# A change to a kernel

A Trainium2 kernel in raw Bass. Each change is traced through the code before it is run; then its result is given, and at the end why.

## The inputs

From the reference program:

~~~python
kernel_name = 'mk_decoder_preln_d1_seqx_r4_39f440'
~~~

The reference program's inputs, by name, type and shape:

~~~text
x: float32 [16, 128, 256]
ctx_1024: float32 [16, 128, 256]
L0_attn_W_qkv: float32 [256, 768]
L0_attn_W_proj: float32 [256, 256]
L0_attn_b_proj: float32 [256]
L0_attn_lambda_q1: float32 [8]
L0_attn_lambda_k1: float32 [8]
L0_attn_lambda_q2: float32 [8]
L0_attn_lambda_k2: float32 [8]
L0_attn_subln_w: float32 [16]
L0_xattn_Wq: float32 [256, 256]
L0_xattn_bq: float32 [256]
L0_xattn_Wk: float32 [256, 256]
L0_xattn_bk: float32 [256]
L0_xattn_Wv: float32 [256, 256]
L0_xattn_bv: float32 [256]
L0_xattn_Wf: float32 [256, 256]
L0_xattn_bf: float32 [256]
L0_ffn_router_w: float32 [256, 16]
L0_ffn_expert_bias: float32 [16]
L0_ffn_shared_w1: float32 [1, 256, 1024]
L0_ffn_shared_w2: float32 [1, 256, 1024]
L0_ffn_shared_w3: float32 [1, 1024, 256]
L0_ffn_routed_w1: float32 [16, 256, 256]
L0_ffn_routed_w2: float32 [16, 256, 256]
L0_ffn_routed_w3: float32 [16, 256, 256]
~~~

## The kernel

This version passes the check below. Parts that the changes do not touch are left out, as marked.

~~~python
from contextlib import ExitStack
import numpy as np
import concourse.bass as bass
from concourse import mybir
ALU = mybir.AluOpType
ACT = mybir.ActivationFunctionType
F32 = mybir.dt.float32
BF16 = mybir.dt.bfloat16
I32 = mybir.dt.int32
U32 = mybir.dt.uint32
AX_X = mybir.AxisListType.X
ds = bass.ds
P = 128
NB, D = 16, 256
T = NB * P
KT = D // P
H, HD = 16, 8
VD = 2 * HD
VP = 32
LAMBDA_INIT = 0.8 - 0.6 * float(np.exp(-0.3 * 12))
EPS = 1e-5
FLT_MAX = float(np.finfo(np.float32).max)
SQ_MAX = (FLT_MAX / VD) ** 0.5 * (1 - 2.0 ** -20)
SUM_MAX = FLT_MAX / VD ** 2
TEMPERATURE = 8.0
NE, RH, SH = 16, 256, 1024
NT = 2 * T // P + NE
ZT, EL = 4, 4
CB = 4
NC = NB // CB
CT = CB * P
PAIRS = [(0, 0), (1, 1), (0, 2), (1, 0), (2, 0), (0, 1)]
Q_RUNS = [(0, 0, 2), (2, 0, 3), (5, 0, 1)]
K_RUNS = [(0, 0, 3), (3, 0, 1), (4, 0, 2)]
HU = H // 2
MU = 2 * HU
MG = P // 2
FETCHES = 2 * (len(Q_RUNS) + len(K_RUNS))
STORES = 3
UNITS, LEAD = 3, 3
STEPS = 2 * NB
KQ = len(PAIRS) * HD
KM = KQ + 3
FS = SH // P
class Own:
    def __init__(self, eng, sem):
        self.eng, self.sem, self.n = eng, sem, 0
    def mark(self, ins):
        ins.then_inc(self.sem, 1)
        self.n += 1
    def settle(self):
        self.eng.wait_ge(self.sem, self.n)
def decoder_layer(nc, x, ctx_1024, W_qkv, W_proj, b_proj, lq1, lk1, lq2, lk2, subln_w,
# ... lines 54 to 56 left out
    with es:
        def sb(name, shape, dt=F32, stack=es):
            return stack.enter_context(nc.sbuf_tensor(name, shape, dt))
        def sem(name):
            return es.enter_context(nc.semaphore(name))
        ps = es.enter_context(nc.psum_tensor("ps", [P, 8, 512], F32))
        X = sb("X", [P, NB, D])
        ident = sb("ident", [P, P])
# ... lines 65 to 67 left out
        minus_half = sb("minus_half", [P, 64])
        bq_c = sb("bq_c", [P, KT])
        bk_c = sb("bk_c", [P, KT])
        sub_c = sb("sub_c", [P, 1])
        lam = sb("lam", [P, 4, HD])
        lw = sb("lw", [P, 8])
        neg_lam = sb("neg_lam", [P, 1])
        class Norm:
            def __init__(self, name, alloc, bank):
                self.st = alloc("st" + name, [P, CB, 6])
                self.mv = alloc("mv" + name, [P, CB, 2])
# ... lines 79 to 88 left out
        norm = Norm("", sb, 0)
        xT = norm.xT
        p2 = ExitStack()
        Wp = sb("Wp", [P, 2, D], F32, p2)
        WT = {n: sb("WT" + n, [P, KT, D], F32, p2) for n in ("q", "k", "v", "f")}
        Cx = sb("Cx", [P, NB, D], F32, p2)
        bp_b = sb("bp_b", [P, D], F32, p2)
        bv_b = sb("bv_b", [P, D], F32, p2)
        bf_b = sb("bf_b", [P, D], F32, p2)
        zero = sb("zero", [P, D], F32, p2)
        fits = sb("fits", [P, CB * 16], F32, p2)
# ... lines 100 to 106 left out
        Wraw = sb("Wraw", [P, 4, KT, D], F32, p1)
# ... lines 108 to 113 left out
        OT = sb("OT", [P, 2, 512], F32, s2)
# ... lines 115 to 124 left out
        def wt(name, shape):
            return wts.enter_context(nc.sbuf_tensor(name, shape, F32, side="right"))
# ... lines 127 to 129 left out
        XN = wt("XN", [P, NB, D])
# ... lines 131 to 134 left out
        s3 = ExitStack()
        On = sb("On", [P, CB * 16, VD], F32, s3)
        oT = sb("oT", [P, CB, 2, P], F32, s3)
        xc = sb("xc", [P, CB, D], F32, s3)
        cT = sb("cT", [P, KT, CT], F32, s3)
        qT = sb("qT", [P, KT, CT], F32, s3)
        kT = sb("kT", [P, KT, CT], F32, s3)
        vp = sb("vp", [P, CB, D], F32, s3)
        nm = sb("nm", [P, CB], F32, s3)
        den = sb("den", [P, CB], F32, s3)
        pr_ = sb("pr_", [P, CB, P], F32, s3)
        pT = sb("pT", [P, CB, P], F32, s3)
        coT = sb("coT", [P, CB, KT * P], F32, s3)
        fo = xc
        s3.close()
        p2.close()
# ... lines 151 to 165 left out
        both = sb("both", [P, NB, NE], F32, sr)
        before = sb("before", [P, NB + 1, NE], F32, sr)
        back = sb("back", [P, NE], F32, sr)
        ones = sb("ones", [P, P], F32, sr)
        earlier = sb("earlier", [P, P], F32, sr)
# ... lines 171 to 188 left out
        V = Own(nc.vector, sem("vector_order"))
        G = Own(nc.gpsimd, sem("gpsimd_order"))
        x_in = [sem(f"x_in{c}") for c in range(NC)]
        W_in, later_in, ctx_in = sem("W_qkv_in"), sem("later_in"), sem("ctx_in")
# ... lines 193 to 201 left out
        m_put = [sem(f"max_put{q}") for q in range(4)]
        s_done, exped, pv_done, o_turned, inverted, weighed, combined = (
            sem(n) for n in ("s_done", "exped", "pv_done", "o_turned", "inverted", "weighed", "combined"))
        wt_turned, wt_put, lam_summed, lam_exped, lam_made, wp_made = (
            sem(n) for n in ("wt_turned", "wt_put", "lam_summed", "lam_exped", "lam_made", "wp_made"))
        o_clipped, o_squared, o_summed, o_eps, o_scaled, bp_added, o_normed = (
            sem(n) for n in ("o_clipped", "o_squared", "o_summed", "o_eps", "o_scaled", "bp_added", "o_normed"))
        ctx_copied, ctx_turned, cT_put, keys_made, kT_put, vals_made, vp_put, o_made = (
            sem(n) for n in ("ctx_copied", "ctx_turned", "cT_put", "keys_made", "kT_put", "vals_made", "vp_put", "o_made"))
        x_added, ctx_added, q_made, qT_put, s_made, nm_made, p_exped, p_normed, p_turned, pT_put = (
            sem(n) for n in ("x_added", "ctx_added", "q_made", "qT_put", "s_made", "nm_made", "p_exped", "p_normed",
                             "p_turned", "pT_put"))
        co_made, coT_put, f_made, fo_put, gelued, x_done = (
            sem(n) for n in ("co_made", "coT_put", "f_made", "fo_put", "gelued", "x_done"))
        zeroed, xT_stored, XN_put = sem("x_slots_zeroed"), sem("xT_stored"), sem("XN_put")
        logits_made, logits_put, sigmoided = sem("logits_made"), sem("logits_put"), sem("sigmoided")
        xT_in = [sem(f"xT_in{c}") for c in range(NC)]
# ... lines 219 to 230 left out
        LATER = 16 * (2 + 3 + 4 + 16 + 4)
        def rows(t, c):
            return t[:, c * CB:(c + 1) * CB, :]
        def batch(s):
            return s // (2 * CB) * CB + s % CB
        def parts_of(q, part):
            return mpart[:, q, 0:6 * HU].rearrange("p (m i a h) -> p i a m h", m=2, i=3, a=2)[:, part, :, :, :]
        def attn_of(c):
            return Ob[:, c * CB:(c + 1) * CB, :, :, :, :].rearrange("p b a k i d -> p (b a k i) d")
        def wide2(v):
            return v[:, :].unsqueeze(1).to_broadcast([P, 2, D])
        def wide(v):
            return v[:, :].unsqueeze(1).to_broadcast([P, NB, NE])
        def per_token(v):
            return v.unsqueeze(2).to_broadcast([P, NB, NE])
        def flat(v):
            return v[:, :, :].rearrange("p j e -> p (j e)")
        def tensor_program():
            t = nc.tensor
            def turn(N, n):
                for j in range(CB):
                    t.wait_ge(N.normed, CB * n + j + 1)
                    if n and j == 0:
                        t.wait_ge(N.put, 2 * n)
                    for k in range(KT):
                        lo = (j % 2 * KT + k) * P
                        r = t.transpose(ps[:, N.bank + j // 2, lo:lo + P], N.xn[:, j, k * P:(k + 1) * P], ident[:, :])
                    if j % 2:
                        r.then_inc(N.turned, 1)
            def qkv(c):
                t.wait_ge(norm.put, 2 * (c + 1))
                for f in range(4):
                    if c:
                        t.wait_ge(rests, 4 * (c - 1) + f + 1)
                    for k in range(KT):
                        r = t.matmul(ps[:, 2 + f, :], Wqk[:, k, f, :, :].rearrange("p d m -> p (d m)"), xT[:, k, :],
                                     start=(k == 0), stop=(k == KT - 1))
                    r.then_inc(qk_made, 1)
                for j in range(CB):
                    if c or j >= 2:
                        t.wait_ge(vt_put, CB * c + j - 1)
                    for k in range(KT):
                        r = t.matmul(ps[:, 6 + j % 2, 0:D], xT[:, k, j * P:(j + 1) * P], Wqkv[:, k, 2 * D:3 * D],
                                     start=(k == 0), stop=(k == KT - 1))
                    r.then_inc(v_made, 1)
            def scores(s, a):
                u, lo, n = s // CB % UNITS, s % CB * P, 2 * s + a
                if a == 0:
                    t.wait_ge(packed[u], 16 * FETCHES * (s // CB // UNITS + 1))
                if n >= 2:
                    t.wait_ge(maxed, n - 1)
                for h in range(4):
                    for m in range(2):
                        at = slice(MG * m, MG * m + KQ)
                        r = t.matmul(ps[:, 2 * a + m, h * P:(h + 1) * P], Qp[u][at, 4 * a + h, lo:lo + P],
                                     Kp[u][at, 4 * a + h, lo:lo + P], start=True, stop=True, tile_position=(MG * m, 0))
                r.then_inc(scored, 1)
            def turn_max(s):
                t.wait_ge(parted, s + 1)
                if s:
                    t.wait_ge(m_copied, s)
                t.transpose(ps[:, 7, 0:P // 2].bitcast(BF16), mpart[:, s % 4, :], identb[:, :]).then_inc(m_turned, 1)
# ... lines 293 to 312 left out
                                 prob[:, n:n + 2, h * P:(h + 1) * P],
                                 start=True, stop=True, tile_position=(0, VP * h))
                r.then_inc(pv_done, 1)
            def turn_weights():
                t.wait_ge(later_in, LATER)
                for i in range(4):
                    if i == 3:
                        t.wait_ge(wt_put, 3)
                    for e in range(KT):
                        for k in range(KT):
                            r = t.transpose(ps[:, 4 + i % 3, k * D + e * P:k * D + (e + 1) * P],
                                            Wraw[:, i, e, k * P:(k + 1) * P], ident[:, :])
                    r.then_inc(wt_turned, 1)
                t.wait_ge(wt_put, 4)
            def turn_context(c):
                t.wait_ge(ctx_copied, c + 1)
                for j in range(CB):
                    for k in range(KT):
                        lo = (j % 2 * KT + k) * P
                        r = t.transpose(ps[:, 6 + j // 2, lo:lo + P], xc[:, j, k * P:(k + 1) * P], ident[:, :])
                    if j % 2:
                        r.then_inc(ctx_turned, 1)
            def project_keys(c):
                t.wait_ge(cT_put, 2 * (c + 1))
                for e in range(KT):
                    for k in range(KT):
                        r = t.matmul(ps[:, 2 + e, :], WT["k"][:, k, e * P:(e + 1) * P], cT[:, k, :],
                                     start=(k == 0), stop=(k == KT - 1))
                    r.then_inc(keys_made, 1)
            def project_queries(c):
                t.wait_ge(norm.put, 2 * (NC + c + 1))
                if c:
                    t.wait_ge(fo_put, 2 * c)
                for e in range(KT):
                    for k in range(KT):
                        r = t.matmul(ps[:, 4 + e, :], WT["q"][:, k, e * P:(e + 1) * P], xT[:, k, :],
                                     start=(k == 0), stop=(k == KT - 1))
                    r.then_inc(q_made, 1)
            def project_values(c):
                t.wait_ge(kT_put, 2 * (c + 1))
                for j in range(CB):
                    for k in range(KT):
                        r = t.matmul(ps[:, 2 + j // 2, j % 2 * D:(j % 2 + 1) * D], cT[:, k, j * P:(j + 1) * P],
                                     WT["v"][:, k, :], start=(k == 0), stop=(k == KT - 1))
                    if j % 2:
                        r.then_inc(vals_made, 1)
            def project_o(c):
                t.wait_ge(vp_put, 2 * (c + 1))
                t.wait_ge(o_normed, c + 1)
                for j in range(CB):
                    for a in range(2):
                        r = t.matmul(ps[:, 2 + j // 2, j % 2 * D:(j % 2 + 1) * D], oT[:, j, a, :], Wp[:, a, :],
                                     start=(a == 0), stop=(a == 1))
                    if j % 2:
                        r.then_inc(o_made, 1)
            def route_logits(c, bank):
                t.wait_ge(norm3.put, 2 * (c + 1))
                for j in range(CB):
                    for k in range(KT):
                        r = t.matmul(ps[:, bank, j * NE:(j + 1) * NE], norm3.xT[:, k, j * P:(j + 1) * P], Wr[:, k, :],
                                     start=(k == 0), stop=(k == KT - 1))
                r.then_inc(logits_made, 1)
            def cross(c):
                more, route = c < NC - 1, c > 0
                if more:
                    turn_context(c + 1)
                    t.wait_ge(x_added, 2 * (c + 1))
                    project_keys(c + 1)
                if c:
                    t.wait_ge(p_exped, c)
                turn(norm, NC + c)
                project_queries(c)
                if route:
                    turn(norm3, c - 1)
                t.wait_ge(qT_put, 2 * (c + 1))
                t.wait_ge(kT_put, 2 * (c + 1))
                for j in range(CB):
                    for k in range(KT):
                        r = t.matmul(ps[:, 0, j * P:(j + 1) * P], qT[:, k, j * P:(j + 1) * P],
                                     kT[:, k, j * P:(j + 1) * P], start=(k == 0), stop=(k == KT - 1))
                r.then_inc(s_made, 1)
                if route:
                    route_logits(c - 1, 1)
                if more:
                    project_values(c + 1)
                for j in range(CB):
                    t.wait_ge(p_normed, CB * c + j + 1)
                    r = t.transpose(ps[:, 4, j * P:(j + 1) * P], pr_[:, j, :], ident[:, :])
                r.then_inc(p_turned, 1)
                t.wait_ge(pT_put, c + 1)
                t.wait_ge(vp_put, 2 * (c + 1))
                for j in range(CB):
                    for e in range(KT):
                        lo = (j % 2 * KT + e) * P
                        r = t.matmul(ps[:, 6 + j // 2, lo:lo + P], vp[:, j, e * P:(e + 1) * P], pT[:, j, :],
                                     start=True, stop=True)
                    if j % 2:
                        r.then_inc(co_made, 1)
                t.wait_ge(coT_put, 2 * (c + 1))
                for j in range(CB):
                    for k in range(KT):
                        r = t.matmul(ps[:, 4 + j // 2, j % 2 * D:(j % 2 + 1) * D], coT[:, j, k * P:(k + 1) * P],
                                     WT["f"][:, k, :], start=(k == 0), stop=(k == KT - 1))
                    if j % 2:
                        r.then_inc(f_made, 1)
                if more:
                    project_o(c + 1)
            def shared_up(c, f):
                n = FS * c + f
                if f == 0:
                    t.wait_ge(xT_in[c], 16)
                if n >= 2:
                    t.wait_ge(gated, n - 1)
                for w, bank in ((W1s, 2 * (f % 2)), (W2s, 2 * (f % 2) + 1)):
                    for k in range(KT):
                        r = t.matmul(ps[:, bank, :], w[:, k, f * P:(f + 1) * P], xTs[c % 2][:, k, :],
                                     start=(k == 0), stop=(k == KT - 1))
                r.then_inc(up_made, 1)
# ... lines 431 to 490 left out
            for j in range(LEAD):
                for a in range(2):
                    scores(j, a)
                if j == 0:
                    turn_weights()
                if j >= 1:
                    t.wait_ge(identb_made, 1)
                    turn_max(j - 1)
# ... lines 499 to 515 left out
            project_values(0)
            t.wait_ge(wp_made, 1)
            project_o(0)
            t.wait_ge(router_in, 32)
            for c in range(NC):
                cross(c)
            t.wait_ge(shared_in, 48)
            t.wait_ge(fo_put, 2 * NC)
            t.wait_ge(p_exped, NC)
            shared_up(0, 0)
            shared_up(0, 1)
            t.wait_ge(coT_put, 2 * NC)
            turn(norm3, NC - 1)
            shared_up(0, 2)
            route_logits(NC - 1, 5)
# ... lines 531 to 565 left out
        def vector_program():
# ... lines 567 to 598 left out
            def split(c):
                if c < NC - 1:
                    v.wait_ge(x_in[c + 1], 16)
                    stats(norm, c + 1, c + 1)
                for f in range(4):
                    n = 4 * c + f
                    v.wait_ge(firsts, n + 1)
                    if n >= 2:
                        v.wait_ge(thirds, n - 1)
                    v.tensor_tensor(rest[:, f % 2, :], ps[:, 2 + f, :], part[:, 0, f, :], ALU.subtract).then_inc(rests, 1)
                    v.wait_ge(rests, n + 1)
                    if c and f == 0:
                        v.wait_ge(parts_stored, 16 * STORES * c)
                    v.tensor_copy(part[:, 1, f, :], rest[:, f % 2, :]).then_inc(seconds, 1)
                    if c < NC - 1 and f == 1:
                        normalize(norm, c + 1, c + 1)
            def max_of(s, a):
                if a == 0 and s >= 4:
                    v.wait_ge(parted, s - 3)
                v.wait_ge(scored, 2 * s + a + 1)
                v.tensor_reduce(nmax[:, s % 4, a, :, :], ps[:, 2 * a:2 * a + 2, :].rearrange("p m (h t) -> p m h t", h=4),
                                AX_X, ALU.max, negate=True).then_inc(maxed, 1)
# ... lines 621 to 625 left out
            def invert(s):
                v.wait_ge(o_turned, s + 1)
                v.reciprocal(rden[:, s % 2, :, :],
                             OT[:, s % 2, :].rearrange("p (a k d) -> p a k d", a=4, k=4)[:, :, :, VD]).then_inc(inverted, 1)
            def prepare_weights():
                v.wait_ge(later_in, LATER)
                for i in range(2):
                    r = v.tensor_tensor(lam[:, 2 * i, :], lam[:, 2 * i, :], lam[:, 2 * i + 1, :], ALU.mult)
                V.mark(r)
                V.settle()
                for i in range(2):
                    r = v.tensor_reduce(lw[:, i:i + 1], lam[:, 2 * i, :], AX_X, ALU.add)
                r.then_inc(lam_summed, 1)
                v.wait_ge(lam_exped, 1)
                V.mark(v.tensor_tensor(lw[:, 4:5], lw[:, 3:4], lw[:, 2:3], ALU.subtract))
                V.settle()
                v.tensor_scalar(neg_lam[:, :], lw[:, 4:5], -LAMBDA_INIT, None, ALU.add).then_inc(lam_made, 1)
                v.tensor_scalar(Wp[:, :, :], Wp[:, :, :], sub_c[:, 0:1], 1.0 - LAMBDA_INIT,
                                ALU.mult, ALU.mult).then_inc(wp_made, 1)
            def clip_o(c):
                v.wait_ge(combined, 2 * CB * (c + 1))
                V.mark(v.tensor_scalar(sq[:, :, :], attn_of(c), 1.0 / VD, SQ_MAX, ALU.mult, ALU.min))
                V.settle()
                v.tensor_scalar(sq[:, :, :], sq[:, :, :], -SQ_MAX, None, ALU.max).then_inc(o_clipped, 1)
            def sum_o(c):
                v.wait_ge(o_squared, c + 1)
# ... lines 652 to 660 left out
            def norm_o(c):
                if c:
                    v.wait_ge(o_scaled, c)
                V.mark(v.tensor_tensor(yo_[:, :], yo_[:, :], fits[:, :], ALU.mult))
                V.settle()
                V.mark(v.tensor_tensor(On[:, :, :], attn_of(c), yo_[:, :].unsqueeze(2).to_broadcast([P, 64, VD]), ALU.mult))
                V.settle()
                v.transpose(oT[:, :, :, :].rearrange("p b a t -> p (b a t)"),
                            On[:, :, :].rearrange("p b d -> p (b d)")).then_inc(o_normed, 1)
            def put_values(c):
                for i in range(2):
                    v.wait_ge(vals_made, 2 * c + i + 1)
                    v.tensor_tensor(vp[:, 2 * i:2 * i + 2, :], ps[:, 2 + i, :].rearrange("p (j d) -> p j d", j=2),
                                    wide2(bv_b), ALU.add).then_inc(vp_put, 1)
            def cross(c):
                more, route = c < NC - 1, c > 0
                for i in range(2):
                    v.wait_ge(o_made, 2 * c + i + 1)
                    v.wait_ge(bp_added, c + 1)
                    xi = X[:, c * CB + 2 * i:c * CB + 2 * i + 2, :]
                    v.tensor_tensor(xi, ps[:, 2 + i, :].rearrange("p (j d) -> p j d", j=2), xi, ALU.add).then_inc(x_added, 1)
                v.wait_ge(x_added, 2 * (c + 1))
                stats(norm, NC + c, c)
                normalize(norm, NC + c, c)
                if route:
                    v.wait_ge(x_done, 2 * c)
                    stats(norm3, c - 1, c - 1)
                if more:
                    clip_o(c + 1)
                if route:
                    if c >= 2:
                        v.wait_ge(XN_put, 16 * (c - 1))
                    normalize(norm3, c - 1, c - 1)
                if more:
                    sum_o(c + 1)
                v.wait_ge(s_made, c + 1)
                V.mark(v.tensor_reduce(nm[:, :], ps[:, 0, :].rearrange("p (j t) -> p j t", j=CB), AX_X, ALU.max, negate=True))
                V.settle()
                v.tensor_scalar(nm[:, :], nm[:, :], 1.0 / TEMPERATURE, None, ALU.mult).then_inc(nm_made, 1)
                if route:
                    v.wait_ge(logits_made, c)
                    v.tensor_copy(score[:, (c - 1) * CB:c * CB, :].rearrange("p j e -> p (j e)"),
                                  ps[:, 1, 0:CB * NE]).then_inc(logits_put, 1)
                v.wait_ge(p_exped, c + 1)
                V.mark(v.reciprocal(den[:, :], den[:, :]))
                V.settle()
                for j in range(CB):
                    v.tensor_scalar(pr_[:, j, :], pr_[:, j, :], den[:, j:j + 1], None, ALU.mult).then_inc(p_normed, 1)
                if more:
                    v.wait_ge(co_made, 2 * (c + 1))
                    put_values(c + 1)
                    norm_o(c + 1)
                for i in range(2):
                    v.wait_ge(f_made, 2 * c + i + 1)
                    v.tensor_tensor(fo[:, 2 * i:2 * i + 2, :], ps[:, 4 + i, :].rearrange("p (j d) -> p j d", j=2),
                                    wide2(bf_b), ALU.add).then_inc(fo_put, 1)
                v.wait_ge(ctx_added, c + 1)
                for i in range(2):
                    v.wait_ge(gelued, 2 * c + i + 1)
                    xi = X[:, c * CB + 2 * i:c * CB + 2 * i + 2, :]
                    v.tensor_tensor(xi, xi, fo[:, 2 * i:2 * i + 2, :], ALU.add).then_inc(x_done, 1)
            def shared_gate(c, f):
                n = FS * c + f
# ... lines 724 to 727 left out
            def shared_add(c, j):
                v.wait_ge(down_made, CB * c + j + 1)
                xj = X[:, c * CB + j, :]
                v.tensor_tensor(xj, ps[:, 4 + j, 0:D], xj, ALU.add).then_inc(shared_added, 1)
            def step(ins):
                V.mark(ins)
                V.settle()
# ... lines 735 to 789 left out
            def gate_routed(n):
                p = n % 2
                v.wait_ge(r_acted, n + 1)
                v.tensor_tensor(sa[:, p, :], sa[:, p, :], ps[:, 2 + p, RH:2 * RH], ALU.mult).then_inc(r_gated, 1)
# ... lines 794 to 799 left out
            def add_routed(c, j):
                b = c * CB + j
                v.scalar_tensor_tensor(X[:, b, :], back_to[0][:, b, :], gate[:, 0, b:b + 1], X[:, b, :],
                                       ALU.mult, ALU.add).then_inc(routed_added, 1)
                v.wait_ge(routed_added, 2 * b + 1)
                v.scalar_tensor_tensor(X[:, b, :], back_to[1][:, b, :], gate[:, 1, b:b + 1], X[:, b, :],
                                       ALU.mult, ALU.add).then_inc(routed_added, 1)
# ... lines 807 to 823 left out
                split(c)
            for j in range(LEAD):
                if j == 1:
                    prepare_weights()
                for a in range(2):
                    max_of(j, a)
            for s in range(STEPS):
# ... lines 831 to 890 left out
                add_routed(3, j)
        def scalar_program():
            a = nc.scalar
            def put_turned(N, n):
                for i in range(2):
                    a.wait_ge(N.turned, 2 * n + i + 1)
                    a.activation(N.xT[:, :, 2 * i * P:2 * (i + 1) * P].rearrange("p k (j t) -> p k j t", j=2),
                                 ps[:, N.bank + i, :].rearrange("p (j k t) -> p k j t", j=2, k=KT),
                                 ACT.Copy).then_inc(N.put, 1)
            def qkv(c):
                for f in range(4):
                    a.wait_ge(qk_made, 4 * c + f + 1)
                    if c and f == 0:
                        a.wait_ge(parts_stored, 16 * STORES * c)
                    a.activation(part[:, 0, f, :], ps[:, 2 + f, :], ACT.Copy).then_inc(firsts, 1)
                if c == 0:
                    a.wait_ge(v_ones, 1)
                for j in range(CB):
                    a.wait_ge(v_made, CB * c + j + 1)
                    a.activation(Vp[:, c * CB + j, :, 0:VD], ps[:, 6 + j % 2, 0:D].rearrange("p (h d) -> p h d", h=H),
                                 ACT.Copy).then_inc(vt_put, 1)
            def copy_max(s):
                a.wait_ge(m_turned, s + 1)
                if s >= 4:
                    a.wait_ge(m_put[s % 4], 32 * (s // 4))
                a.activation(mT[:, s % 4, :], ps[:, 7, 0:P // 2].bitcast(BF16), ACT.Copy).then_inc(m_copied, 1)
# ... lines 917 to 922 left out
            def square_o(c):
                a.wait_ge(o_clipped, c + 1)
                a.activation(sq[:, :, :], sq[:, :, :], ACT.Square).then_inc(o_squared, 1)
            def put_context(c):
                if c >= 2:
                    a.wait_ge(x_done, 2 * (c - 1))
                a.activation(xc[:, :, :], rows(Cx, c), ACT.Copy).then_inc(ctx_copied, 1)
                for i in range(2):
                    a.wait_ge(ctx_turned, 2 * c + i + 1)
                    a.activation(cT[:, :, 2 * i * P:2 * (i + 1) * P].rearrange("p k (j t) -> p k j t", j=2),
                                 ps[:, 6 + i, :].rearrange("p (j k t) -> p k j t", j=2, k=KT), ACT.Copy).then_inc(cT_put, 1)
            def put_keys(c):
                for e in range(KT):
                    a.wait_ge(keys_made, KT * c + e + 1)
                    a.activation(kT[:, e, :], ps[:, 2 + e, :], ACT.Identity, bias=bk_c[:, e:e + 1]).then_inc(kT_put, 1)
            def cross(c):
                more, route = c < NC - 1, c > 0
                if more:
                    put_context(c + 1)
                put_turned(norm, NC + c)
                if more:
                    square_o(c + 1)
                for e in range(KT):
                    a.wait_ge(q_made, KT * c + e + 1)
                    a.activation(qT[:, e, :], ps[:, 4 + e, :], ACT.Identity, bias=bq_c[:, e:e + 1]).then_inc(qT_put, 1)
                if route:
                    if c >= 2:
                        a.wait_ge(xT_stored, 16 * (c - 1))
                    put_turned(norm3, c - 1)
                a.wait_ge(s_made, c + 1)
                if more:
                    put_keys(c + 1)
                a.wait_ge(nm_made, c + 1)
                for j in range(CB):
                    r = a.activation(pr_[:, j, :], ps[:, 0, j * P:(j + 1) * P], ACT.Exp, scale=1.0 / TEMPERATURE,
                                     bias=nm[:, j:j + 1], accum_out=den[:, j:j + 1])
                r.then_inc(p_exped, 1)
                a.wait_ge(p_turned, c + 1)
                a.activation(pT[:, :, :].rearrange("p b t -> p (b t)"), ps[:, 4, :], ACT.Copy).then_inc(pT_put, 1)
                for i in range(2):
                    a.wait_ge(co_made, 2 * c + i + 1)
                    a.activation(coT[:, 2 * i:2 * i + 2, :].rearrange("p j t -> p (j t)"), ps[:, 6 + i, :],
                                 ACT.Copy).then_inc(coT_put, 1)
                a.wait_ge(fo_put, 2 * (c + 1))
                for i in range(2):
                    a.activation(fo[:, 2 * i:2 * i + 2, :], fo[:, 2 * i:2 * i + 2, :], ACT.Gelu).then_inc(gelued, 1)
            def shared_silu(c, f):
                n = FS * c + f
                a.wait_ge(up_made, n + 1)
                if n >= 2:
                    a.wait_ge(gated, n - 1)
                a.activation(sil[:, f % 2, :], ps[:, 2 * (f % 2), :], ACT.Silu).then_inc(silued, 1)
# ... lines 975 to 992 left out
            def store_y(n):
                p = n % 2
                a.wait_ge(y_put, n + 1)
                a.dma_start(y_slots[n * P:(n + 1) * P, :], yo[:, p, :]).then_inc(stored[p], 16)
            put_turned(norm, 0)
            for c in range(NC):
                qkv(c)
                if c < NC - 1:
                    put_turned(norm, c + 1)
            for i, n in enumerate(("q", "k", "v", "f")):
                a.wait_ge(wt_turned, i + 1)
                a.activation(WT[n][:, :, :], ps[:, 4 + i % 3, :].rearrange("p (k e) -> p k e", k=KT), ACT.Copy).then_inc(wt_put, 1)
            a.wait_ge(lam_summed, 1)
            a.activation(lw[:, 2:4], lw[:, 0:2], ACT.Exp).then_inc(lam_exped, 1)
            copy_max(0)
            copy_max(1)
# ... lines 1009 to 1061 left out
            def add_bias(c):
                g.tensor_tensor(rows(X, c), rows(X, c), bp_b[:, :].unsqueeze(1).to_broadcast([P, CB, D]),
                                ALU.add).then_inc(bp_added, 1)
            def split(c):
                if c < NC - 1:
                    scale(norm, c + 1)
                for f in range(4):
                    g.wait_ge(seconds, 4 * c + f + 1)
                    if c and f == 0:
                        g.wait_ge(parts_stored, 16 * STORES * c)
                    g.tensor_tensor(part[:, 2, f, :], rest[:, f % 2, :], part[:, 1, f, :], ALU.subtract).then_inc(thirds, 1)
# ... lines 1073 to 1104 left out
            def cross(c):
                scale(norm, NC + c)
                if c:
                    scale(norm3, c - 1)
                g.wait_ge(norm.normed, CB * (NC + c + 1))
                g.tensor_tensor(rows(X, c), rows(X, c), rows(Cx, c), ALU.add).then_inc(ctx_added, 1)
                if c < NC - 1:
                    scale_o(c + 1)
                    add_bias(c + 1)
# ... lines 1114 to 1168 left out
        def sync_program():
# ... lines 1170 to 1173 left out
            def later(dst, src):
                q.dma_start(dst, src).then_inc(later_in, 16)
            def row(w, n):
                return w.rearrange("(o n) -> o n", o=1).to_broadcast([P, n])
# ... lines 1178 to 1199 left out
            def route_store(c):
                q.wait_ge(norm3.put, 2 * (c + 1))
                q.dma_start(xT_all[c], norm3.xT[:, :, :]).then_inc(xT_stored, 16)
                q.dma_start(rows(XN, c), norm3.xn[:, :, :]).then_inc(XN_put, 16)
            def fetch_xT(c):
                if c >= 2:
                    q.wait_ge(up_made, FS * (c - 1))
                q.wait_ge(xT_stored, 16 * (c + 1))
                q.dma_start(xTs[c % 2][:, :, :], xT_all[c]).then_inc(xT_in[c], 16)
# ... lines 1209 to 1213 left out
            def put_out(c):
                q.wait_ge(routed_added, 2 * CB * (c + 1))
                q.dma_start(rows(ov, c), rows(X, c)).then_inc(out_stored, 16)
# ... lines 1217 to 1220 left out
            with nc.allow_non_contiguous_dma(reason="short vectors, once"):
                later(bq_c[:, :], bq.rearrange("(t p) -> p t", p=P))
                later(bk_c[:, :], bk.rearrange("(t p) -> p t", p=P))
            for dst, src in ((bp_b, b_proj), (bv_b, bv), (bf_b, bf)):
                later(dst[:, :], row(src, D))
            for i, w in enumerate((lq1, lk1, lq2, lk2)):
                later(lam[:, i, :], row(w, HD))
# ... lines 1228 to 1256 left out
            for n in range(0, NT, ZT):
                q.dma_start(x_slots[n * P:(n + ZT) * P, :].rearrange("(n p) d -> p n d", p=P),
                            zero[:, :].unsqueeze(1).to_broadcast([P, ZT, D])).then_inc(zeroed, 16)
            for c in range(NC - 1):
                route_store(c)
            q.wait_ge(qT_put, 2 * NC)
            q.wait_ge(norm.turned, 2 * 2 * NC)
            fetch_xT(0)
            fetch_xT(1)
# ... lines 1266 to 1290 left out
_INS = ['x', 'ctx_1024', 'L0_attn_W_qkv', 'L0_attn_W_proj', 'L0_attn_b_proj', 'L0_attn_lambda_q1',
# ... lines 1292 to 1295 left out
def scratch(nc):
    return [nc.dram_tensor("qk_parts", (NC, 4, 3, HD, MU, CT), BF16, kind="Internal").ap(),
            nc.dram_tensor("xT_all", (NC, P, KT, CT), F32, kind="Internal").ap(),
            nc.dram_tensor("x_slots", (NT * P, D), F32, kind="Internal").ap(),
            nc.dram_tensor("y_slots", (NT * P, D), F32, kind="Internal").ap()]
def kernel(**inputs):
# ... lines 1302 to 1305 left out
    for name in _INS:
        a = np.ascontiguousarray(inputs[name])
        arrays[f"in_{name}_dram"] = a
        args.append(nc.dram_tensor(f"in_{name}_dram", a.shape, F32, kind="ExternalInput").ap())
    args.append(nc.dram_tensor("out_0_dram", (NB, P, D), F32, kind="ExternalOutput").ap())
# ... lines 1311 to 1315 left out
~~~

## The check

Each version is built for the chip and then run in the instruction-level simulator with its race detector on. The run must end, and the outputs must be finite and agree with the reference within bounds. A version can fail by a data race, a semaphore race, a deadlock, NaN or inf, wrong values, a read of memory that it has not written, or a refusal by the build. The simulator fills memory that was never written with NaN and refuses most reads of bytes that still belong to an earlier tile.

## Change 1, to the kernel above

~~~diff
--- before.py
+++ after.py
@@ -68,6 +68,7 @@
         minus_half = sb("minus_half", [P, 64])
         bq_c = sb("bq_c", [P, KT])
         bk_c = sb("bk_c", [P, KT])
+        bv_c = sb("bv_c", [P, KT])
         sub_c = sb("sub_c", [P, 1])
         lam = sb("lam", [P, 4, HD])
         lw = sb("lw", [P, 8])
@@ -90,10 +91,12 @@
         xT = norm.xT
         p2 = ExitStack()
         Wp = sb("Wp", [P, 2, D], F32, p2)
-        WT = {n: sb("WT" + n, [P, KT, D], F32, p2) for n in ("q", "k", "v", "f")}
+        WfT, A_T, M_T = (sb(n, [P, KT, D], F32, p2) for n in ("WfT", "A_T", "M_T"))
+        kb_c = sb("kb_c", [P, KT], F32, p2)
+        lift = sb("lift", [P, KT], F32, p2)
+        bv_x = sb("bv_x", [P, KT, P], F32, p2)
         Cx = sb("Cx", [P, NB, D], F32, p2)
         bp_b = sb("bp_b", [P, D], F32, p2)
-        bv_b = sb("bv_b", [P, D], F32, p2)
         bf_b = sb("bf_b", [P, D], F32, p2)
         zero = sb("zero", [P, D], F32, p2)
         fits = sb("fits", [P, CB * 16], F32, p2)
@@ -137,14 +140,12 @@
         oT = sb("oT", [P, CB, 2, P], F32, s3)
         xc = sb("xc", [P, CB, D], F32, s3)
         cT = sb("cT", [P, KT, CT], F32, s3)
-        qT = sb("qT", [P, KT, CT], F32, s3)
         kT = sb("kT", [P, KT, CT], F32, s3)
         vp = sb("vp", [P, CB, D], F32, s3)
         nm = sb("nm", [P, CB], F32, s3)
         den = sb("den", [P, CB], F32, s3)
         pr_ = sb("pr_", [P, CB, P], F32, s3)
         pT = sb("pT", [P, CB, P], F32, s3)
-        coT = sb("coT", [P, CB, KT * P], F32, s3)
         fo = xc
         s3.close()
         p2.close()
@@ -202,17 +203,17 @@
         m_put = [sem(f"max_put{q}") for q in range(4)]
         s_done, exped, pv_done, o_turned, inverted, weighed, combined = (
             sem(n) for n in ("s_done", "exped", "pv_done", "o_turned", "inverted", "weighed", "combined"))
-        wt_turned, wt_put, lam_summed, lam_exped, lam_made, wp_made = (
-            sem(n) for n in ("wt_turned", "wt_put", "lam_summed", "lam_exped", "lam_made", "wp_made"))
+        lifted, wf_turned, wf_put, a_made, a_put, b_made, b_put, m_made, m_put_ = (
+            sem(n) for n in ("lifted", "wf_turned", "wf_put", "a_made", "a_put", "b_made", "b_put", "m_made", "m_put"))
+        lam_summed, lam_exped, lam_made, wp_made = (
+            sem(n) for n in ("lam_summed", "lam_exped", "lam_made", "wp_made"))
         o_clipped, o_squared, o_summed, o_eps, o_scaled, bp_added, o_normed = (
             sem(n) for n in ("o_clipped", "o_squared", "o_summed", "o_eps", "o_scaled", "bp_added", "o_normed"))
         ctx_copied, ctx_turned, cT_put, keys_made, kT_put, vals_made, vp_put, o_made = (
             sem(n) for n in ("ctx_copied", "ctx_turned", "cT_put", "keys_made", "kT_put", "vals_made", "vp_put", "o_made"))
-        x_added, ctx_added, q_made, qT_put, s_made, nm_made, p_exped, p_normed, p_turned, pT_put = (
-            sem(n) for n in ("x_added", "ctx_added", "q_made", "qT_put", "s_made", "nm_made", "p_exped", "p_normed",
-                             "p_turned", "pT_put"))
-        co_made, coT_put, f_made, fo_put, gelued, x_done = (
-            sem(n) for n in ("co_made", "coT_put", "f_made", "fo_put", "gelued", "x_done"))
+        x_added, ctx_added, s_made, nm_made, p_exped, p_turned, pT_put = (
+            sem(n) for n in ("x_added", "ctx_added", "s_made", "nm_made", "p_exped", "p_turned", "pT_put"))
+        f_made, fo_put, gelued, x_done = (sem(n) for n in ("f_made", "fo_put", "gelued", "x_done"))
         zeroed, xT_stored, XN_put = sem("x_slots_zeroed"), sem("xT_stored"), sem("XN_put")
         logits_made, logits_put, sigmoided = sem("logits_made"), sem("logits_put"), sem("sigmoided")
         xT_in = [sem(f"xT_in{c}") for c in range(NC)]
@@ -237,8 +238,6 @@
             return mpart[:, q, 0:6 * HU].rearrange("p (m i a h) -> p i a m h", m=2, i=3, a=2)[:, part, :, :, :]
         def attn_of(c):
             return Ob[:, c * CB:(c + 1) * CB, :, :, :, :].rearrange("p b a k i d -> p (b a k i) d")
-        def wide2(v):
-            return v[:, :].unsqueeze(1).to_broadcast([P, 2, D])
         def wide(v):
             return v[:, :].unsqueeze(1).to_broadcast([P, NB, NE])
         def per_token(v):
@@ -313,17 +312,35 @@
                                  prob[:, n:n + 2, h * P:(h + 1) * P],
                                  start=True, stop=True, tile_position=(0, VP * h))
                 r.then_inc(pv_done, 1)
-            def turn_weights():
+            def multiply_weights():
                 t.wait_ge(later_in, LATER)
-                for i in range(4):
-                    if i == 3:
-                        t.wait_ge(wt_put, 3)
+                for e in range(KT):
+                    for k in range(KT):
+                        r = t.transpose(ps[:, 4, k * D + e * P:k * D + (e + 1) * P],
+                                        Wraw[:, 3, e, k * P:(k + 1) * P], ident[:, :])
+                r.then_inc(wf_turned, 1)
+                t.wait_ge(lifted, 1)
+                for k in range(KT):
                     for e in range(KT):
-                        for k in range(KT):
-                            r = t.transpose(ps[:, 4 + i % 3, k * D + e * P:k * D + (e + 1) * P],
-                                            Wraw[:, i, e, k * P:(k + 1) * P], ident[:, :])
-                    r.then_inc(wt_turned, 1)
-                t.wait_ge(wt_put, 4)
+                        r = t.matmul(ps[:, 5, k * D:(k + 1) * D], Wraw[:, 1, e, k * P:(k + 1) * P], Wraw[:, 0, e, :],
+                                     start=(e == 0), stop=(e == KT - 1))
+                r.then_inc(a_made, 1)
+                for e in range(KT):
+                    for k in range(KT):
+                        r = t.matmul(ps[:, 6, e:e + 1], Wraw[:, 0, k, e * P:(e + 1) * P], bk_c[:, k:k + 1],
+                                     start=(k == 0), stop=(k == KT - 1))
+                t.wait_ge(wf_put, 1)
+                for e in range(KT):
+                    r = t.matmul(ps[:, 6, D:2 * D], bv_x[:, e, :], WfT[:, e, :], start=(e == 0), stop=(e == KT - 1))
+                r.then_inc(b_made, 1)
+                for k in range(KT):
+                    for e in range(KT):
+                        r = t.matmul(ps[:, 4, k * D:(k + 1) * D], Wraw[:, 2, e, k * P:(k + 1) * P], WfT[:, e, :],
+                                     start=(e == 0), stop=(e == KT - 1))
+                r.then_inc(m_made, 1)
+                t.wait_ge(a_put, 1)
+                t.wait_ge(b_put, 2)
+                t.wait_ge(m_put_, 1)
             def turn_context(c):
                 t.wait_ge(ctx_copied, c + 1)
                 for j in range(CB):
@@ -336,24 +353,15 @@
                 t.wait_ge(cT_put, 2 * (c + 1))
                 for e in range(KT):
                     for k in range(KT):
-                        r = t.matmul(ps[:, 2 + e, :], WT["k"][:, k, e * P:(e + 1) * P], cT[:, k, :],
+                        r = t.matmul(ps[:, 2 + e, :], A_T[:, k, e * P:(e + 1) * P], cT[:, k, :],
                                      start=(k == 0), stop=(k == KT - 1))
                     r.then_inc(keys_made, 1)
-            def project_queries(c):
-                t.wait_ge(norm.put, 2 * (NC + c + 1))
-                if c:
-                    t.wait_ge(fo_put, 2 * c)
-                for e in range(KT):
-                    for k in range(KT):
-                        r = t.matmul(ps[:, 4 + e, :], WT["q"][:, k, e * P:(e + 1) * P], xT[:, k, :],
-                                     start=(k == 0), stop=(k == KT - 1))
-                    r.then_inc(q_made, 1)
             def project_values(c):
                 t.wait_ge(kT_put, 2 * (c + 1))
                 for j in range(CB):
                     for k in range(KT):
                         r = t.matmul(ps[:, 2 + j // 2, j % 2 * D:(j % 2 + 1) * D], cT[:, k, j * P:(j + 1) * P],
-                                     WT["v"][:, k, :], start=(k == 0), stop=(k == KT - 1))
+                                     M_T[:, k, :], start=(k == 0), stop=(k == KT - 1))
                     if j % 2:
                         r.then_inc(vals_made, 1)
             def project_o(c):
@@ -381,40 +389,30 @@
                 if c:
                     t.wait_ge(p_exped, c)
                 turn(norm, NC + c)
-                project_queries(c)
                 if route:
                     turn(norm3, c - 1)
-                t.wait_ge(qT_put, 2 * (c + 1))
+                t.wait_ge(norm.put, 2 * (NC + c + 1))
                 t.wait_ge(kT_put, 2 * (c + 1))
                 for j in range(CB):
                     for k in range(KT):
-                        r = t.matmul(ps[:, 0, j * P:(j + 1) * P], qT[:, k, j * P:(j + 1) * P],
+                        r = t.matmul(ps[:, 0, j * P:(j + 1) * P], xT[:, k, j * P:(j + 1) * P],
                                      kT[:, k, j * P:(j + 1) * P], start=(k == 0), stop=(k == KT - 1))
                 r.then_inc(s_made, 1)
                 if route:
                     route_logits(c - 1, 1)
                 if more:
                     project_values(c + 1)
-                for j in range(CB):
-                    t.wait_ge(p_normed, CB * c + j + 1)
+                t.wait_ge(p_exped, c + 1)
+                if c:
+                    t.wait_ge(fo_put, CB * c)
+                for j in range(CB):
                     r = t.transpose(ps[:, 4, j * P:(j + 1) * P], pr_[:, j, :], ident[:, :])
                 r.then_inc(p_turned, 1)
                 t.wait_ge(pT_put, c + 1)
                 t.wait_ge(vp_put, 2 * (c + 1))
                 for j in range(CB):
-                    for e in range(KT):
-                        lo = (j % 2 * KT + e) * P
-                        r = t.matmul(ps[:, 6 + j // 2, lo:lo + P], vp[:, j, e * P:(e + 1) * P], pT[:, j, :],
-                                     start=True, stop=True)
-                    if j % 2:
-                        r.then_inc(co_made, 1)
-                t.wait_ge(coT_put, 2 * (c + 1))
-                for j in range(CB):
-                    for k in range(KT):
-                        r = t.matmul(ps[:, 4 + j // 2, j % 2 * D:(j % 2 + 1) * D], coT[:, j, k * P:(k + 1) * P],
-                                     WT["f"][:, k, :], start=(k == 0), stop=(k == KT - 1))
-                    if j % 2:
-                        r.then_inc(f_made, 1)
+                    t.matmul(ps[:, 4 + j // 2, j % 2 * D:(j % 2 + 1) * D], pT[:, j, :], vp[:, j, :],
+                             start=True, stop=True).then_inc(f_made, 1)
                 if more:
                     project_o(c + 1)
             def shared_up(c, f):
@@ -491,8 +489,8 @@
             for j in range(LEAD):
                 for a in range(2):
                     scores(j, a)
-                if j == 0:
-                    turn_weights()
+                if j == 1:
+                    multiply_weights()
                 if j >= 1:
                     t.wait_ge(identb_made, 1)
                     turn_max(j - 1)
@@ -520,11 +518,10 @@
             for c in range(NC):
                 cross(c)
             t.wait_ge(shared_in, 48)
-            t.wait_ge(fo_put, 2 * NC)
+            t.wait_ge(fo_put, CB * NC)
             t.wait_ge(p_exped, NC)
             shared_up(0, 0)
             shared_up(0, 1)
-            t.wait_ge(coT_put, 2 * NC)
             turn(norm3, NC - 1)
             shared_up(0, 2)
             route_logits(NC - 1, 5)
@@ -642,6 +639,22 @@
                 v.tensor_scalar(neg_lam[:, :], lw[:, 4:5], -LAMBDA_INIT, None, ALU.add).then_inc(lam_made, 1)
                 v.tensor_scalar(Wp[:, :, :], Wp[:, :, :], sub_c[:, 0:1], 1.0 - LAMBDA_INIT,
                                 ALU.mult, ALU.mult).then_inc(wp_made, 1)
+            def lift_queries():
+                v.wait_ge(later_in, LATER)
+                V.mark(v.tensor_reduce(lift[:, :], Wraw[:, 0, :, :], AX_X, ALU.add))
+                V.settle()
+                V.mark(v.tensor_tensor(lift[:, :], bq_c[:, :], lift[:, :], ALU.subtract))
+                V.settle()
+                V.mark(v.tensor_scalar(lift[:, :], lift[:, :], 1.0 / D, None, ALU.mult))
+                V.settle()
+                v.tensor_copy(bv_x[:, :, :], bv_c[:, :].unsqueeze(2).to_broadcast([P, KT, P]))
+                for e in range(KT):
+                    r = v.tensor_scalar(Wraw[:, 0, e, :], Wraw[:, 0, e, :], lift[:, e:e + 1], None, ALU.add)
+                r.then_inc(lifted, 1)
+            def put_biases():
+                v.wait_ge(b_made, 1)
+                v.tensor_copy(kb_c[:, :], ps[:, 6, 0:KT]).then_inc(b_put, 1)
+                v.tensor_tensor(bf_b[:, :], ps[:, 6, D:2 * D], bf_b[:, :], ALU.add).then_inc(b_put, 1)
             def clip_o(c):
                 v.wait_ge(combined, 2 * CB * (c + 1))
                 V.mark(v.tensor_scalar(sq[:, :, :], attn_of(c), 1.0 / VD, SQ_MAX, ALU.mult, ALU.min))
@@ -670,8 +683,8 @@
             def put_values(c):
                 for i in range(2):
                     v.wait_ge(vals_made, 2 * c + i + 1)
-                    v.tensor_tensor(vp[:, 2 * i:2 * i + 2, :], ps[:, 2 + i, :].rearrange("p (j d) -> p j d", j=2),
-                                    wide2(bv_b), ALU.add).then_inc(vp_put, 1)
+                    v.tensor_copy(vp[:, 2 * i:2 * i + 2, :],
+                                  ps[:, 2 + i, :].rearrange("p (j d) -> p j d", j=2)).then_inc(vp_put, 1)
             def cross(c):
                 more, route = c < NC - 1, c > 0
                 for i in range(2):
@@ -705,15 +718,12 @@
                 V.mark(v.reciprocal(den[:, :], den[:, :]))
                 V.settle()
                 for j in range(CB):
-                    v.tensor_scalar(pr_[:, j, :], pr_[:, j, :], den[:, j:j + 1], None, ALU.mult).then_inc(p_normed, 1)
+                    v.wait_ge(f_made, CB * c + j + 1)
+                    v.scalar_tensor_tensor(fo[:, j, :], ps[:, 4 + j // 2, j % 2 * D:(j % 2 + 1) * D], den[:, j:j + 1],
+                                           bf_b[:, :], ALU.mult, ALU.add).then_inc(fo_put, 1)
                 if more:
-                    v.wait_ge(co_made, 2 * (c + 1))
                     put_values(c + 1)
                     norm_o(c + 1)
-                for i in range(2):
-                    v.wait_ge(f_made, 2 * c + i + 1)
-                    v.tensor_tensor(fo[:, 2 * i:2 * i + 2, :], ps[:, 4 + i, :].rearrange("p (j d) -> p j d", j=2),
-                                    wide2(bf_b), ALU.add).then_inc(fo_put, 1)
                 v.wait_ge(ctx_added, c + 1)
                 for i in range(2):
                     v.wait_ge(gelued, 2 * c + i + 1)
@@ -824,6 +834,9 @@
                 split(c)
             for j in range(LEAD):
                 if j == 1:
+                    lift_queries()
+                if j == 2:
+                    put_biases()
                     prepare_weights()
                 for a in range(2):
                     max_of(j, a)
@@ -891,12 +904,12 @@
                 add_routed(3, j)
         def scalar_program():
             a = nc.scalar
-            def put_turned(N, n):
+            def put_turned(N, n, plus=0.0):
                 for i in range(2):
                     a.wait_ge(N.turned, 2 * n + i + 1)
                     a.activation(N.xT[:, :, 2 * i * P:2 * (i + 1) * P].rearrange("p k (j t) -> p k j t", j=2),
                                  ps[:, N.bank + i, :].rearrange("p (j k t) -> p k j t", j=2, k=KT),
-                                 ACT.Copy).then_inc(N.put, 1)
+                                 ACT.Copy, bias=plus).then_inc(N.put, 1)
             def qkv(c):
                 for f in range(4):
                     a.wait_ge(qk_made, 4 * c + f + 1)
@@ -934,17 +947,14 @@
             def put_keys(c):
                 for e in range(KT):
                     a.wait_ge(keys_made, KT * c + e + 1)
-                    a.activation(kT[:, e, :], ps[:, 2 + e, :], ACT.Identity, bias=bk_c[:, e:e + 1]).then_inc(kT_put, 1)
+                    a.activation(kT[:, e, :], ps[:, 2 + e, :], ACT.Identity, bias=kb_c[:, e:e + 1]).then_inc(kT_put, 1)
             def cross(c):
                 more, route = c < NC - 1, c > 0
                 if more:
                     put_context(c + 1)
-                put_turned(norm, NC + c)
+                put_turned(norm, NC + c, 1.0)
                 if more:
                     square_o(c + 1)
-                for e in range(KT):
-                    a.wait_ge(q_made, KT * c + e + 1)
-                    a.activation(qT[:, e, :], ps[:, 4 + e, :], ACT.Identity, bias=bq_c[:, e:e + 1]).then_inc(qT_put, 1)
                 if route:
                     if c >= 2:
                         a.wait_ge(xT_stored, 16 * (c - 1))
@@ -959,11 +969,7 @@
                 r.then_inc(p_exped, 1)
                 a.wait_ge(p_turned, c + 1)
                 a.activation(pT[:, :, :].rearrange("p b t -> p (b t)"), ps[:, 4, :], ACT.Copy).then_inc(pT_put, 1)
-                for i in range(2):
-                    a.wait_ge(co_made, 2 * c + i + 1)
-                    a.activation(coT[:, 2 * i:2 * i + 2, :].rearrange("p j t -> p (j t)"), ps[:, 6 + i, :],
-                                 ACT.Copy).then_inc(coT_put, 1)
-                a.wait_ge(fo_put, 2 * (c + 1))
+                a.wait_ge(fo_put, CB * (c + 1))
                 for i in range(2):
                     a.activation(fo[:, 2 * i:2 * i + 2, :], fo[:, 2 * i:2 * i + 2, :], ACT.Gelu).then_inc(gelued, 1)
             def shared_silu(c, f):
@@ -999,9 +1005,9 @@
                 qkv(c)
                 if c < NC - 1:
                     put_turned(norm, c + 1)
-            for i, n in enumerate(("q", "k", "v", "f")):
-                a.wait_ge(wt_turned, i + 1)
-                a.activation(WT[n][:, :, :], ps[:, 4 + i % 3, :].rearrange("p (k e) -> p k e", k=KT), ACT.Copy).then_inc(wt_put, 1)
+            for tile, bank, made, put in ((WfT, 4, wf_turned, wf_put), (A_T, 5, a_made, a_put), (M_T, 4, m_made, m_put_)):
+                a.wait_ge(made, 1)
+                a.activation(tile[:, :, :], ps[:, bank, :].rearrange("p (k e) -> p k e", k=KT), ACT.Copy).then_inc(put, 1)
             a.wait_ge(lam_summed, 1)
             a.activation(lw[:, 2:4], lw[:, 0:2], ACT.Exp).then_inc(lam_exped, 1)
             copy_max(0)
@@ -1221,7 +1227,8 @@
             with nc.allow_non_contiguous_dma(reason="short vectors, once"):
                 later(bq_c[:, :], bq.rearrange("(t p) -> p t", p=P))
                 later(bk_c[:, :], bk.rearrange("(t p) -> p t", p=P))
-            for dst, src in ((bp_b, b_proj), (bv_b, bv), (bf_b, bf)):
+                later(bv_c[:, :], bv.rearrange("(t p) -> p t", p=P))
+            for dst, src in ((bp_b, b_proj), (bf_b, bf)):
                 later(dst[:, :], row(src, D))
             for i, w in enumerate((lq1, lk1, lq2, lk2)):
                 later(lam[:, i, :], row(w, HD))
@@ -1259,7 +1266,7 @@
                             zero[:, :].unsqueeze(1).to_broadcast([P, ZT, D])).then_inc(zeroed, 16)
             for c in range(NC - 1):
                 route_store(c)
-            q.wait_ge(qT_put, 2 * NC)
+            q.wait_ge(s_made, NC)
             q.wait_ge(norm.turned, 2 * 2 * NC)
             fetch_xT(0)
             fetch_xT(1)
~~~

### Trace

1. Hunks in order.
- New `bv_c` [P, KT].
- `WT`, `bv_b` go; `WfT`, `A_T`, `M_T`, `kb_c`, `lift`, `bv_x` [P, KT, P] come.
- `qT`, `coT` go, which moves later s3 addresses.
- New semaphores `lifted`, `wf_turned`, `wf_put`, `a_made`, `a_put`, `b_made`, `b_put`, `m_made`, `m_put_` (named "m_put"); gone are `wt_*`, `q_made`, `qT_put`, `p_normed`, `co_made`, `coT_put`.
- `wide2` goes.
- `multiply_weights` replaces `turn_weights`: banks 4, 5, 6, then 4.
- `project_keys` uses `A_T`, `project_values` uses `M_T`, `project_queries` goes.
- Tensor `cross`: scores read `xT`; one matmul per j into bank `4 + j // 2`, each incrementing `f_made`.
- Weights are made at `j == 1`; the tail waits `fo_put, CB * NC`.
- Vector: `lift_queries`, `put_biases`, plain copy in `put_values`, `scalar_tensor_tensor` into `fo`, `put_values`/`norm_o` after it.
- Scalar: `put_turned` with `bias=plus`, `kb_c`, three weight copies.
- Sync: `bv_c` load, `q.wait_ge(s_made, NC)`.

2. Counts and names. `LATER = 16 * (2 + 3 + 4 + 16 + 4)`: the column loads go from 2 to 3 and the row loads from 3 to 2, so the total stays 29 DMAs. The list `m_put` uses names "max_put0" to "max_put3", so the name "m_put" is free. `fo_put` now gains 4 per chunk; its waits are `CB * c`, `CB * (c + 1)` and `CB * NC` = 16, all reachable. `b_put` gains 2 and is awaited at 2. SBUF loses one 2 KiB weight tile, `bv_b`, `qT` and `coT`, and gains about 1 KiB.

3. Can the start deadlock? Vector runs `max_of(0, a)`, then `lift_queries` at j = 1, which needs only `later_in`. Tensor runs `scores(1, 0)` with n = 2, waiting `maxed` 1, and `scores(1, 1)` waiting `maxed` 2; both come from j = 0. `multiply_weights` then waits `lifted`, given at vector j = 1. Vector does `max_of(1, a)` on `scored` 3 and 4, already given, then `put_biases` waits `b_made`. That needs `wf_put`, the first scalar copy after `wf_turned`. `a_put`, `m_put_` follow in tensor's order, and `lam_summed` comes from `prepare_weights` right after `put_biases`. No cycle appears in these lines.

4. Banks in `multiply_weights`. Bank 4 is read by the `WfT` copy and rewritten by the M matmuls; `t.wait_ge(wf_put, 1)` stands between them. In bank 6 the groups are column 0 (e = 0), column 1 (e = 1) and columns 256 to 511. Each closes before the next `start`, so a cleared bit never meets an open sum. `put_biases` reads bank 6 after `b_made`, which rides on the last matmul into it; meanwhile tensor writes bank 4 and scalar reads bank 5. The three closing waits hold tensor until all readers finish. In `lift_queries` the `bv_x` copy carries no increment of its own; `lifted` rides on the last `tensor_scalar` two instructions later, and tensor reads `bv_x` after it. The loop `for i in range(2)` in `prepare_weights` leans on the same last-instruction increment, and the vector queue is in order. This is a minor risk only.

5. Algebra. `xT` holds xn + 1. `lift` = (bq − rowsum(Wq)) / D is added along each row, so Wq'(xn + 1) = Wq·xn + rowsum + lift·sum(xn) + bq − rowsum, which is Wq·xn + bq if sum(xn) = 0. That rests on `normalize`, which is left out. A_T = Wkᵀ·Wq' as [ctx dim, x dim], `kb_c` = Wq'ᵀ·bk, M_T = Wvᵀ·Wfᵀ, and `bf_b` gains Wf·bv. The division by `den` moves after the P·V product, where tokens lie on partitions. The result agrees up to rounding. An immediate `bias` on `ACT.Copy` is a builder matter; the Trainium skill does not say whether it is refused.

6. The new f matmuls and their reader, c = 0. Tensor, after `pT_put` 1 and `vp_put` 2:
- j = 0: bank 4, columns 0 to 255, `f_made` = 1.
- j = 1: bank 4, columns 256 to 511, `f_made` = 2.
- j = 2, 3: bank 5, `f_made` = 3, 4.
No wait stands between these four matmuls. Vector at j = 0 runs `v.wait_ge(f_made, CB * c + j + 1)`, a wait for 1, and reads `ps[:, 4, 0:256]` on all 128 partitions. Is that read ordered against the j = 1 matmul into the same bank? The only edge is from the j = 0 matmul, and tensor does not wait for `fo_put` inside the loop. The read is therefore concurrent with the j = 1 write, as the read at j = 2 is with the j = 3 write to bank 5. The old code incremented `f_made` only `if j % 2` and read whole banks. The Trainium skill page "PSUM — Partial Sum Buffer" states that a TensorE write and a VectorE read on one bank and quadrant collide even at disjoint columns. For c = 1 the waits are 5 to 8 and for c = 3 they are 13 to 16, with the same gap. On the chip the reciprocal and `V.settle()` may delay the read, but no semaphore orders it.

7. `vp` and `oT` after the removed `v.wait_ge(co_made, ...)`. `put_values(1)` overwrites `vp`, which the f matmuls of c = 0 read; vector has passed `f_made` 4 by then, so all four are complete. Banks 2 and 3 are rewritten by `project_o(c + 1)` only after `vp_put` reaches `2 * (c + 2)`.

8. `fo` is `xc`. `fo` of chunk 0 overwrites what `turn_context(1)` read; those transposes precede the f matmuls on tensor, and the write follows `f_made`. `put_context(2)` waits `x_done` 2 before its own overwrite.

9. Waits that left with `project_queries` and `coT`. `norm.put` at `2 * (NC + c + 1)` is restored before the scores. `fo_put` is restored before the bank 4 transposes: at c = 1 it waits for 4. `xT` is now read by the score matmuls; its next writer, `put_turned(norm, NC + c + 1)`, follows scalar's `a.wait_ge(s_made, c + 1)`. `kT` is guarded by that same wait. `pr_` is rewritten by the exp of c + 1 after scalar's `p_turned` wait. `den` is read by vector before `nm_made` of c + 1, several settled instructions earlier. Banks 6 and 7 lose their co traffic, so dropping `coT_put` in the tail leaves the `cT` copies, awaited through `cT_put`. The banks of `norm3` and whatever `xTs` overlays after s3 shifts are in lines left out.

10. Weighing. No build refusal or deadlock follows from the printed lines, and the values look right on paper. The missing order of step 6 holds on every schedule, since no semaphore edge joins the j = 1 matmul and the j = 0 read of bank 4. It is met first in `cross(0)`. The `bv_x` ordering of step 4 and the Copy bias are smaller possibilities. The forecast is a PSUM bank conflict reported as a data race.

Verdict before the run: it fails with a data race (chance of passing: 27 in 100).

### Result

The version failed with a data race.

~~~text
PsumBankConflict: PSUM bank conflict (core 0): DVE READ(ps) and the earlier PE WRITE(ps) both use PSUM bank 4, partitions 0-31, and nothing orders them: the earlier instruction is PE instruction #1496 and engine DVE is only synchronized with PE instructions through #1495.
Prior Instruction I-2007 :  PE Matmult out=[dt.float32@ps_set+2304:[[4096, 128], [1, 256]]] in=[dt.float32@vp_set+256:[[1024, 128], [1, 256]], dt.float32@pT_set+128:[[512, 128], [1, 128]]] start_tensor_calc=True stop_tensor_calc=True tile_size=(128, 128) tile_position=(0, 0)  update:S[f_made]++1
Current Instruction I-5967 : DVE TensorScalarPtr wait:S[f_made]>=1 out=[dt.float32@xc_set:[[1024, 128], [1, 256]]] in=[dt.float32@ps_set+2048:[[4096, 128], [1, 256]], dt.float32@den_set:[[4, 128], [1, 1]], dt.float32@bf_b_set:[[256, 128], [1, 256]]] op0=AluOpType.mult reverse0=False op1=AluOpType.add reverse1=False apply_transpose=False is_tensor_scalar_addr=False is_scalar_tensor_tensor=True is_tensor_tensor_scan=False negate_second_output=False  update:S[fo_put]++1
~~~

## Trying a fix

Step 6 found this fault: in `cross(0)` DVE I-5967 waits for `f_made` 1, PE #1495, and reads `ps` bank 4 beside the j = 1 matmul I-2007, PE #1496. Each read must wait for its bank's second matmul: 2, 2, 4, 4 past `CB * c`.

~~~diff
--- before.py
+++ after.py
@@ -719,5 +719,5 @@
                 V.settle()
                 for j in range(CB):
-                    v.wait_ge(f_made, CB * c + j + 1)
+                    v.wait_ge(f_made, CB * c + j // 2 * 2 + 2)
                     v.scalar_tensor_tensor(fo[:, j, :], ps[:, 4 + j // 2, j % 2 * D:(j % 2 + 1) * D], den[:, j:j + 1],
                                            bf_b[:, :], ALU.mult, ALU.add).then_inc(fo_put, 1)
~~~

Both matmuls into bank 4, then both into bank 5, now precede the vector reads of that bank, for every chunk. The largest wait is 16, the total given, and Tensor issues the four matmuls without waiting on `fo_put`, so no cycle arises. Bank 4 is next written after `fo_put` reaches `CB * c`. What remains is a fault hidden so far: an overlay in left-out lines, or values if rows of `xn` do not sum to zero. A pass is likely. Chance of passing: 79 in 100.

The patched version passed the check.

The patched version passed in the simulator; it was not run on a chip. The run confirms that the wait on each bank's second matmul clears the report, and the hidden overlay or value fault left open did not show. This cures the fault for banks 4 and 5 alike. It gives up only letting a bank's first read begin before its second matmul is done. The "must" above is too strict: a wait on the tensor side, holding the second matmul until `fo_put` counts the first read, would also order the pair.

## Why change 1 failed

The Trainium skill page "PSUM — Partial Sum Buffer" gives the rule: guard by bank × quadrant, not by address, since disjoint columns collide too. Before the change, `if j % 2` let `f_made` rise only after all the matmuls of a bank, so the whole-bank read was ordered. By that page, an overlap on a chip raises `PSUM_COLLISION` and can return wrong data; whether these two overlap in time there is not run.

The trace in hindsight. Step 6 decided it, and it holds: it named the bank, the wait and the unordered matmul.

The patched version leaves `lift_queries`, `bias=plus` and the algebra unchanged and passes. So the simulator accepts the `bv_x` ordering of step 4, the build accepts the Copy bias, and the values agree within bounds; none of that settles the chip. The twin conflict on bank 5 (j = 2 against j = 3) was not reported, and the same patched line closes it. Step 5 rested on the left-out `normalize`, step 2's DMA total in part on left-out loads, and step 9 left the `norm3` banks and the `xTs` overlay open.

To carry over. When a change makes a matmul semaphore finer, one increment per slice, map each slice to its PSUM bank. Every matmul that writes that bank and quadrant must be ordered before or after the read, not only the one that fills its columns: the reader waits for the matmul, or the matmul waits for the reader.
